# A change to a kernel

A Trainium2 kernel in raw Bass. Each change is traced through the code before it is run; then its result is given, and at the end why.

## The inputs

From the reference program:

~~~python
kernel_name = 'mk_perceiver_d1_seqx_r2_d4f21a'
~~~

The reference program's inputs, by name, type and shape:

~~~text
x: float32 [1, 512, 512]
ctx_768: float32 [1, 8192, 384]
L0_xattn_Wq: float32 [512, 512]
L0_xattn_bq: float32 [512]
L0_xattn_Wk: float32 [384, 512]
L0_xattn_bk: float32 [512]
L0_xattn_Wv: float32 [384, 512]
L0_xattn_bv: float32 [512]
L0_xattn_Wo: float32 [512, 512]
L0_xattn_bo: float32 [512]
L0_attn_Wq: float32 [512, 512]
L0_attn_Wk: float32 [512, 512]
L0_attn_Wv: float32 [512, 512]
L0_attn_Wo: float32 [512, 512]
L0_ffn_gate_w: float32 [512, 8]
L0_ffn_gate_b: float32 [8]
L0_ffn_w1: float32 [8, 512, 2048]
L0_ffn_b1: float32 [8, 2048]
L0_ffn_w2: float32 [8, 2048, 512]
L0_ffn_b2: float32 [8, 512]
~~~

## The kernel

This version passes the check below. Parts that the changes do not touch are left out, as marked.

~~~python
import numpy as np
import concourse.bass as bass
from concourse import mybir
from contextlib import ExitStack
F32 = mybir.dt.float32
F32R = mybir.dt.float32r
I32 = mybir.dt.int32
ALU = mybir.AluOpType
ACT = mybir.ActivationFunctionType
AX = mybir.AxisListType
P = 128
T, C, CK = 512, 512, 384
N = 8192
H, D = 16, 32
NT = T // P
NC = C // P
NK = CK // P
G, HG = NC, P // D
EPS = 1e-5
E, HID = 8, 2048
KB = 512
# ... lines 22 to 24 left out
RING = 4
def bank(ps, i, n=512):
    return ps[:, i * 512:i * 512 + n]
def next_place(nc):
    return (nc.sbuf_base + 31) // 32 * 32
# ... lines 30 to 44 stand in the diff
        for t in tiles:
            dve.bn_stats(self.stats[:, t, :], src[:, t, :]).then_inc(self.stats_done, 1)
        for t in tiles:
            dve.wait_ge(self.stats_done, before * NT + t + 1)
            dve.bn_aggr(self.mv[:, t, :], self.stats[:, t, :]).then_inc(self.mv_done, 1)
    def scalar_roots(self, act, before):
        act.wait_ge(self.mv_done, before * NT + NT)
        act.activation(self.std[:, :], self.mv[:, :, 1], ACT.Sqrt, bias=self.eps[:, 0:1]).then_inc(self.std_done, 1)
    def vector_normalise(self, dve, before, src, dst):
        dve.wait_ge(self.std_done, before + 1)
        dve.reciprocal(self.rstd[:, :], self.std[:, :]).then_inc(self.rstd_done, 1)
        dve.wait_ge(self.rstd_done, before + 1)
        for t in range(NT):
            dve.tensor_scalar(dst[:, t, :], src[:, t, :], self.mv[:, t, 0:1], self.rstd[:, t:t + 1],
                              ALU.subtract, ALU.mult).then_inc(self.xn_done, 1)
# ... lines 60 to 71 left out
    def scalar_keep(self, act, before, dst):
        for k in range(1, NC, 2):
            act.wait_ge(self.turned, before * NC + k + 1)
            act.copy(dst[:, k, :], bank(self.ps, k)).then_inc(self.act_kept, 1)
# ... lines 76 to 82 stand in the diff
        def sb(ctx, name, shape, dt=F32):
            return ctx.enter_context(nc.sbuf_tensor(name, shape, dt))
        def sem(ctx, name):
            return ctx.enter_context(nc.semaphore(name))
        qs = wide[:, :, :].rearrange("p (j g) t -> p j g t", j=HG)
        qf = x1
        wk = [sb(outer, f"wk_{x}", [P, NK, C], F32R) for x in "hl"]
        wv = [sb(outer, f"wv_{x}", [P, NK, C], F32R) for x in "hl"]
        craw = sb(outer, "ctx_raw", [P, NK, KB])
        dacc_at = next_place(nc)
        dacc = sb(outer, "den_acc", [P, G, HG, T])
        ctxT = d["ctxT"].rearrange("(k p) n -> p k n", p=P)
        with ExitStack() as ctx:
            ks_at = next_place(nc)
            ks = sb(ctx, "k_stack", [P, G, HG, KB], F32R)
            khl = [sb(ctx, f"k_split{i}", [P, 2, KB], F32R) for i in range(2)]
# ... lines 99 to 102 left out
            pr = [sb(ctx, f"probs{i}", [P, HG, T]) for i in range(RING - 1)] + [x1]
# ... lines 104 to 124 left out
            with nc.Block() as block:
# ... lines 126 to 140 left out
                    def stack(b, g):
                        sp.wait_ge(kl_kept, b * G + g + 1)
                        for j in range(HG):
                            for half in range(2):
                                sp.dma_start(ks[64 * half:64 * half + 64, g, j, :].bitcast(F32),
                                             khl[g % 2][D * j:D * j + D, :, :].bitcast(F32)).then_inc(k_stacked[g], 16)
# ... lines 147 to 373 left out
                def _(dve):
# ... lines 375 to 410 left out
                    def blocks(it, first=False, last=False):
                        for par in range(2):
                            b = it * 2 + par
                            end = last and par == 1
                            for i in range(U):
# ... lines 416 to 427 left out
                                if c == 2:
# ... lines 429 to 432 left out
                                    else:
                                        if not (first and par == 0 and g == 1):
                                            dve.wait_ge(o_kept, b * G + g - 1)
                                        keep_o(b, g - 1, n - 2)
                    blocks(0, first=True)
                    with dve.Fori(1, NB // 2 - 1) as it:
                        blocks(it)
# ... lines 440 to 453 stand in the diff
        c_in, k_made, v_made, kv_kept, stored = \
            [sem(n) for n in ("g_c_in", "g_k_made", "g_v_made", "g_kv_kept", "g_stored")]
        ctxT = d["ctxT"].rearrange("(k p) n -> p k n", p=P)
# ... lines 457 to 485 left out
            def _(pool):
                pool.memset(even[:, :], 1.0 / N)
            @block.scalar
            def _(act):
                with act.Fori(0, NB) as b:
                    act.wait_ge(stored, b * 32 + 32)
                    for g in range(G):
                        act.wait_ge(k_made, b * G + g + 1)
                        act.activation(kb[:, g, :], bank(ps, g), ACT.Identity, bias=s.bk[:, g:g + 1])\
                           .then_inc(kv_kept, 1)
            @block.vector
            def _(dve):
                with dve.Fori(0, NB) as b:
                    dve.wait_ge(stored, b * 32 + 32)
                    for c in range(CB):
                        dve.wait_ge(v_made, b * CB + c + 1)
                        dve.tensor_copy(vb[:, c, :], bank(ps, 4 + c)).then_inc(kv_kept, 1)
def general_heads(s, d, kT_d, v_d, even, oacc):
    nc, ps = s.nc, s.ps
    o_d, m_d = [nc.dram_tensor(n, (C, T), F32).ap() for n in ("o_d", "mean_d")]
    CLAMP = 10000.0
    NS = N // 512
    with ExitStack() as ctx:
# ... lines 509 to 515 stand in the diff
        own, flag, mx, nmx = sb("g_own", [P, 1]), sb("g_flag", [P, 1]), sb("g_mx", [P, 1]), sb("g_nmx", [P, 1])
        den, rden = sb("g_den", [P, 1]), sb("g_rden", [P, 1])
        mean, om = [eq[:, i * G * T:(i + 1) * G * T].rearrange("p (g t) -> p g t", g=G) for i in range(2)]
# ... lines 519 to 573 left out
            def _(pool):
                pool.memset(mt[:, :], 0.0).then_inc(stored, 32)
            @block.scalar
            def _(act):
                with act.Fori(0, H) as h:
                    with act.Fori(0, NT) as t:
                        r = h * NT + t
                        act.wait_ge(max_done, r + 1)
                        act.activation(sc[:, :], sc[:, :], ACT.Exp, bias=nmx[:, 0:1], accum_out=den[:, 0:1])\
                           .then_inc(e_done, 1)
# ... lines 584 to 621 left out
def general_cross(s, d, oacc):
    nc = s.nc
    kT_d, v_d = nc.dram_tensor("kT_d", (C, N), F32).ap(), nc.dram_tensor("v_d", (N, C), F32).ap()
# ... lines 625 to 631 stand in the diff
            return ctx.enter_context(nc.sbuf_tensor(name, shape, dt))
        def sem(name):
# ... lines 634 to 642 stand in the diff
        wo_in, xb_in = sem("wo_in"), sem("xb_in")
        wide_b = (E * HID // P, E * C // P)
        braw = [sb(f"bias_{i}", [P, n]) for i, n in enumerate(wide_b)]
# ... lines 646 to 654 stand in the diff
                sp.dma_start(wo[:, :, :], d["Wo"].rearrange("(k p) n -> p k n", p=P)).then_inc(wo_in, 16)
                sp.dma_start(bo[:, :], d["bo"].partition_broadcast(P)).then_inc(xb_in, 16)
                sp.dma_start(x[:, :, :], d["x"].rearrange("(t p) c -> p t c", p=P)).then_inc(xb_in, 16)
# ... lines 658 to 669 left out
            def _(pe):
# ... lines 671 to 676 left out
                for g in range(G):
                    pe.wait_ge(o_ready, g + 1)
                    for t in range(NT):
                        last = pe.matmul(bank(ps, 4 + t), on[:, g, t * P:t * P + P], wo[:, g, :],
# ... lines 681 to 691 stand in the diff
                for i in range(2):
                    pool.wait_ge(bias_high, i + 1)
                    pool.tensor_tensor(bl[i][:, :], braw[i][:, :], bh[i][:, :].bitcast(F32), ALU.subtract)\
                        .then_inc(bias_low, 1)
            @block.vector
            def _(dve):
                for g in range(G):
                    dve.wait_ge(den_made, g + 1)
# ... lines 700 to 721 stand in the diff
                    act.wait_ge(div_done, g + 1)
                    act.activation(on[:, g, :], on[:, g, :], ACT.Identity, bias=s.bv[:, g:g + 1])\
                       .then_inc(o_ready, 1)
# ... lines 725 to 737 stand in the diff
        loaded, o_ready, y_made, out_sum = [sem(n) for n in ("f_loaded", "o_ready", "y_made", "out_sum")]
        with nc.Block() as block:
            @block.sync
            def _(sp):
                sp.dma_start(wo[:, :, :], d["Wo"].rearrange("(k p) n -> p k n", p=P)).then_inc(loaded, 16)
                sp.dma_start(bo[:, :], d["bo"].partition_broadcast(P)).then_inc(loaded, 16)
                sp.dma_start(x[:, :, :], d["x"].rearrange("(t p) c -> p t c", p=P)).then_inc(loaded, 16)
# ... lines 745 to 754 left out
            def _(dve):
                for t in range(NT):
                    dve.wait_ge(y_made, t + 1)
                    dve.wait_ge(out_sum, t + 1)
                    dve.tensor_tensor(x_out[:, t, :], x[:, t, :], bank(ps, t), ALU.add)
            @block.scalar
            def _(act):
                for g in range(G):
                    act.activation(oacc[:, g, :], oacc[:, g, :], ACT.Identity, bias=s.bv[:, g:g + 1])\
                       .then_inc(o_ready, 1)
            @block.gpsimd
            def _(pool):
# ... lines 767 to 773 stand in the diff
            return ctx.enter_context(nc.sbuf_tensor(name, shape, dt))
# ... lines 775 to 798 stand in the diff
        tot = sum(width)
# ... lines 800 to 814 stand in the diff
                for half, part in enumerate((qh, ql)):
                    src = part[D * j:D * j + D, g:g + 2, :].bitcast(F32).rearrange("p g t -> p (g t)")
                    eng.dma_start(qs[64 * half:64 * half + 64, j, g:g + 2, :].bitcast(F32)
                                  .rearrange("p g t -> p (g t)"),
                                  src.unsqueeze(1).broadcast_to([D, 2, 2 * T])).then_inc(q_in[g // 2], 16)
        def stack_k(eng, g):
            eng.wait_ge(kl_done, g + 2)
            for j in range(HG):
                for half in range(2):
                    eng.dma_start(ks[64 * half:64 * half + 64, j, g:g + 2, :].bitcast(F32)
                                  .rearrange("p g t -> p (g t)"),
                                  khl[D * j:D * j + D, :, g:g + 2, :].bitcast(F32)
                                  .rearrange("p s g t -> p s (g t)")).then_inc(k_in[g // 2], 16)
# ... lines 828 to 834 stand in the diff
                    for i in range(2):
                        if g == 0:
                            pe.wait_ge(wl_done, i + 1)
# ... lines 838 to 844 left out
                for t in range(NT):
                    pe.wait_ge((ql_done, kl_done)[t % 2], t // 2 + 1)
                    for k in range(NC):
                        for m, (a, b) in enumerate(parts):
                            last = pe.matmul(bank(ps, t), xnT[b][:, k, t * P:t * P + P], (wh, wl)[a][2][:, k, :],
                                             start=(k == 0 and m == 0), stop=(k == NC - 1 and m == 2))
# ... lines 851 to 858 stand in the diff
                       .then_inc(xl_kept, 1)
                for g in range(G):
                    dve.wait_ge(proj, 2 * g + 1)
# ... lines 862 to 866 left out
                    dve.tensor_tensor(ql[:, g, :], qf[:, g, :], qh[:, g, :].bitcast(F32), ALU.subtract)\
                       .then_inc(ql_done, 1)
                    dve.wait_ge(k_step, g + 1)
                    dve.tensor_tensor(khl[:, 1, g, :], bank(ps, 2 * g + 1), khl[:, 0, g, :].bitcast(F32),
# ... lines 871 to 882 stand in the diff
                    act.wait_ge(proj, 2 * g + 2)
                    act.copy(khl[:, 0, g, :], bank(ps, 2 * g + 1)).then_inc(k_step, 1)
                for t in range(NT):
                    act.wait_ge(proj, 2 * G + t + 1)
# ... lines 887 to 892 stand in the diff
            def _(pool):
                for i in range(3):
                    pool.wait_ge(wh_done, i + 1)
                    pool.tensor_tensor(wl[i][:, :, :], w[i][:, :, :], wh[i][:, :, :].bitcast(F32), ALU.subtract)\
                        .then_inc(wl_done, 1)
# ... lines 898 to 911 stand in the diff
                stack_q(sp, 2)
                stack_k(sp, 2)
            @block.tensor
            def _(pe):
                def scores(h):
# ... lines 917 to 924 left out
                def turn(h):
# ... lines 926 to 930 left out
                    for c in range(NT):
                        for t in range(c, NT):
                            at = 1536 + tfirst[c] + (t - c) * P
# ... lines 934 to 966 left out
            def _(dve):
                def finish(h):
                    dve.wait_ge(e_done, h * NT + NT)
                    dve.reciprocal(rden[:, h, :], den[:, h, :]).then_inc(r_done, 1)
                    dve.wait_ge(r_done, h + 1)
                    for t in (0, 1, 3):
                        p = sc[h % SR][:, kept[t]:kept[t] + width[t]]
                        dve.tensor_scalar(p, p, rden[:, h, t:t + 1], None, ALU.mult).then_inc(n_done, 1)
# ... lines 975 to 1005 left out
                keep_o(G - 1)
                for t in range(NT):
# ... lines 1008 to 1014 stand in the diff
                    g, j = h // HG, h % HG
                    act.wait_ge(t_made, h + 1)
                    if h >= 2 * HG and h % HG == 0:
                        act.wait_ge(o_made, h // HG - 1)
# ... lines 1019 to 1021 left out
                for h in range(H):
                    act.wait_ge(nm_done, h + 1)
                    for t in range(NT):
                        p = sc[h % SR][:, kept[t]:kept[t] + width[t]]
                        act.activation(p, p, ACT.Exp, bias=nmx[:, h, t:t + 1],
                                       accum_out=den[:, h, t:t + 1]).then_inc(e_done, 1)
# ... lines 1028 to 1031 left out
            def _(pool):
                def scale(h):
# ... lines 1034 to 1037 left out
                for h in range(H):
                    if h >= SR:
                        pool.wait_ge(m_done, (h - SR + 1) * NT)
                    pool.tensor_scalar(bias[h % SR][:, :], strip[:, :], 2.0 ** (-8.0 / H * (h + 1)), None, ALU.mult)\
                        .then_inc(bias_done, 1)
                    if h >= 2:
                        scale(h - 2)
                scale(H - 2)
                scale(H - 1)
NEG = -3.0e38
def feed_forward(s, d, x, out):
    nc, ps = s.nc, s.ps
    HC = HID // 512
    TILES = T // P + E
    with ExitStack() as ctx:
        def sb(name, shape, dt=F32):
            return ctx.enter_context(nc.sbuf_tensor(name, shape, dt))
        def sem(name):
            return ctx.enter_context(nc.semaphore(name))
# ... lines 1057 to 1068 left out
        wh = [sb(f"wsplit_h{i}", [P, 4, 512], F32R) for i in range(HC)]
        wl = [sb(f"wsplit_l{i}", [P, 4, 512], F32R) for i in range(HC)]
        wh_done, wl_done, w2_used, h_made = [sem(n) for n in ("wh_done", "wl_done", "w2_used", "h_made")]
# ... lines 1072 to 1085 left out
        with ExitStack() as rc:
            def rb(name, shape, dt=F32):
                return rc.enter_context(nc.sbuf_tensor(name, shape, dt))
# ... lines 1089 to 1107 left out
            step, lg_made, shifted, exped, rank_made, oh_ready, put_done, slots_made, cleared = \
                [rc.enter_context(nc.semaphore(n)) for n in ("r_step", "lg_made", "shifted", "exped", "rank_made",
# ... lines 1110 to 1164 left out
                def _(pool):
                    pool.memset(brow[:, :].bitcast(F32), 0.0)
                    pool.memset(pick[:, :].bitcast(F32), 0.0).then_inc(cleared, 1)
                    pool.wait_ge(cleared, 1)
                    pool.memset(pick[0:2, :].bitcast(F32), 1.0)
# ... lines 1170 to 1256 left out
        with ExitStack() as ec:
            def eb(name, shape, dt=F32):
                return ec.enter_context(nc.sbuf_tensor(name, shape, dt))
            def esem(name):
                return ec.enter_context(nc.semaphore(name))
# ... lines 1262 to 1445 left out
DEN_MIN, DEN_MAX = 1e-6, 1e20
def layer(nc, d, out):
    s = Stage()
    s.nc = nc
    with ExitStack() as ctx:
        def sb(name, shape, dt=F32):
            return ctx.enter_context(nc.sbuf_tensor(name, shape, dt))
        s.ps = ctx.enter_context(nc.psum_tensor("psum", [P, 4096], F32))
        s.ident = sb("ident", [P, P])
        s.cols = sb("cols", [P, 12])
        s.bq, s.bk, s.bv = s.cols[:, 0:4], s.cols[:, 4:8], s.cols[:, 8:12]
        s.eps = sb("eps", [P, 1])
        s.ones = sb("ones", [P, P])
# ... lines 1459 to 1464 stand in the diff
        wide = attention.enter_context(nc.sbuf_tensor("wide", [P, 16, 512], F32R))
        s.w = [nc.alloc_sbuf_tensor_at(f"w{n}_s", [P, NC, C], F32, offset=s.wide_at + 4 * i * NC * C)
               for i, n in enumerate("qkvo")]
        s.w_loaded = ctx.enter_context(nc.semaphore("s_loaded"))
# ... lines 1469 to 1480 stand in the diff
    import concourse.bacc as bacc
    from concourse.bass_utils import run_bass_kernel_spmd
    f = lambda n: np.asarray(inputs[n])
    col = lambda a: np.ascontiguousarray(a.reshape(-1, P).T)
    arrays = {
# ... lines 1486 to 1498 left out
        "iota_m": np.arange(P, dtype=np.float32) - P,
        "token": np.arange(1, T + 1, dtype=np.float32).reshape(NT, P).T.copy(),
        "marks": P * np.arange(T // P + 9, dtype=np.float32),
# ... lines 1502 to 1507 stand in the diff
    d = {n: nc.dram_tensor("in_" + n, a.shape, mybir.dt.from_np(a.dtype), kind="ExternalInput").ap()
         for n, a in arrays.items()}
    out = nc.dram_tensor("out", (T, C), F32, kind="ExternalOutput").ap()
# ... lines 1511 to 1513 left out
~~~

## The check

Each version is built for the chip and then run in the instruction-level simulator with its race detector on. The run must end, and the outputs must be finite and agree with the reference within bounds. A version can fail by a data race, a semaphore race, a deadlock, NaN or inf, wrong values, a read of memory that it has not written, or a refusal by the build. The simulator fills memory that was never written with NaN and refuses most reads of bytes that still belong to an earlier tile.

## Change 1, to the kernel above

~~~diff
--- before.py
+++ after.py
@@ -30,15 +30,15 @@
 class Stage:
     pass
 class LayerNorm:
-    def __init__(self, s, ctx):
+    def __init__(self, s, ctx, name="ln"):
         nc = s.nc
         self.ps, self.eps, self.ident = s.ps, s.eps, s.ident
         self.stats, self.mv, self.std, self.rstd = \
-            [ctx.enter_context(nc.sbuf_tensor("ln_" + n, shape, F32))
+            [ctx.enter_context(nc.sbuf_tensor(name + "_" + n, shape, F32))
              for n, shape in (("stats", [P, NT, 6]), ("mv", [P, NT, 2]), ("std", [P, NT]), ("rstd", [P, NT]))]
         (self.stats_done, self.mv_done, self.std_done, self.rstd_done, self.xn_done, self.turned, self.dve_kept,
          self.act_kept) = \
-            [ctx.enter_context(nc.semaphore("ln_" + n))
+            [ctx.enter_context(nc.semaphore(name + "_" + n))
              for n in ("stats_done", "mv_done", "std_done", "rstd_done", "xn_done", "turned", "dve_kept", "act_kept")]
     def vector_moments(self, dve, before, src, tile=None):
         tiles = range(NT) if tile is None else (tile,)
@@ -76,7 +76,7 @@
     def wait_kept(self, eng, before):
         eng.wait_ge(self.dve_kept, (before + 1) * NC // 2)
         eng.wait_ge(self.act_kept, (before + 1) * NC // 2)
-def cross_attention(s, d, wide, oacc, x1, bad):
+def cross_attention(s, d, wide, oacc, x1):
     nc, ps = s.nc, s.ps
     outer = ExitStack()
     with outer:
@@ -440,14 +440,22 @@
                     blocks(NB // 2 - 1, last=True)
                     dve.wait_ge(o_kept, NB * G - 1)
                     keep_o(NB - 1, G - 1, NB * U)
-        test_and_output(s, d, oacc, dacc, x1, bad)
+        test_and_output(s, d, oacc, dacc, x1)
+def again(s, name):
+    s.general.append(s.nc.alloc_semaphore(name))
+    return s.general[-1]
+def clear_general(s):
+    s.nc.all_engine_barrier()
+    s.nc.clear_and_free_semaphores(s.general)
+    s.general = []
+    s.nc.all_engine_barrier()
 def general_keys_values(s, d, kT_d, v_d, even):
     nc, ps = s.nc, s.ps
     with ExitStack() as ctx:
         def sb(name, shape, dt=F32):
             return ctx.enter_context(nc.sbuf_tensor(name, shape, dt))
         def sem(name):
-            return ctx.enter_context(nc.semaphore(name))
+            return again(s, name)
         wk, wv = sb("g_wk", [P, NK, C]), sb("g_wv", [P, NK, C])
         cx = sb("g_ctx", [P, NK, KB])
         kb, vb = sb("g_k", [P, G, KB]), sb("g_v", [P, CB, C])
@@ -509,7 +517,7 @@
         def sb(name, shape, dt=F32):
             return ctx.enter_context(nc.sbuf_tensor(name, shape, dt))
         def sem(name):
-            return ctx.enter_context(nc.semaphore(name))
+            return again(s, name)
         q, k, v = sb("g_qh", [D, P]), sb("g_kh", [D, N]), sb("g_vh", [P, N // P, D])
         sc, eq, pT = sb("g_sc", [P, N]), sb("g_eq", [P, N]), sb("g_pT", [P, N // P, P])
         ot, mt = sb("g_ot", [D, P]), sb("g_mt", [D, P])
@@ -625,7 +633,14 @@
     with nc.sbuf_tensor("g_even", [P, P], F32) as even:
         general_keys_values(s, d, kT_d, v_d, even)
         general_heads(s, d, kT_d, v_d, even, oacc)
-def test_and_output(s, d, oacc, dacc, x_out, bad):
+def sums(act, s, layer, g, junk, den, rden, o, junk_free):
+    at = (layer * G + g) * 3
+    for i, (src, scale) in enumerate(((den, 1.0), (rden, 1.0), (o, 0.0))):
+        if 3 * g + i:
+            act.wait_ge(junk_free, 3 * g + i)
+        act.activation(junk[:, :], src, ACT.Copy, scale=scale, accum_out=s.sums[:, at + i:at + i + 1])\
+           .then_inc(junk_free, 1)
+def test_and_output(s, d, oacc, dacc, x_out):
     nc, ps = s.nc, s.ps
     with ExitStack() as ctx:
         def sb(name, shape, dt=F32):
@@ -634,9 +649,7 @@
             return ctx.enter_context(nc.semaphore(name))
         rden = sb("rden", [P, G, T])
         on = sb("o_divided", [P, G, T])
-        low = sb("low", [P, G, T])
-        mid = sb("mid", [P, G, T])
-        okm = sb("ok_min", [P, 1])
+        junk = sb("junk", [P, T])
         wo = sb("wo_t", [P, NC, C])
         bo = sb("bo_t", [P, C])
         x = sb("x_t", [P, NT, C])
@@ -646,9 +659,8 @@
         bh = [sb(f"bias_h{i}", [P, n], F32R) for i, n in enumerate(wide_b)]
         bl = [sb(f"bias_l{i}", [P, n], F32R) for i, n in enumerate(wide_b)]
         bias_in, bias_high, bias_low = sem("bias_in"), sem("bias_high"), sem("bias_low")
-        den_made, rec_done, div_done, o_ready, low_done, mid_done, min_done, sum_made, y_made, out_sum = \
-            [sem(n) for n in ("den_made", "rec_done", "div_done", "o_ready_t", "low_done", "mid_done",
-                              "min_done", "sum_made", "y_made_t", "out_sum_t")]
+        den_made, rec_done, div_done, o_ready, y_made, out_sum, junk_free = \
+            [sem(n) for n in ("den_made", "rec_done", "div_done", "o_ready_t", "y_made_t", "out_sum_t", "junk_free")]
         with nc.Block() as block:
             @block.sync
             def _(sp):
@@ -681,11 +693,8 @@
                                          start=(g == 0), stop=(g == G - 1))
                         if g == G - 1:
                             last.then_inc(y_made, 1)
-                pe.wait_ge(min_done, 1)
-                pe.matmul(ps[:, 0:1], s.ones[:, :], okm[:, :], start=True, stop=True).then_inc(sum_made, 1)
             @block.gpsimd
             def _(pool):
-                pool.tensor_scalar(mid[:, :, :], oacc[:, :, :], 0.0, 0.0, ALU.mult, ALU.is_equal).then_inc(mid_done, 1)
                 pool.wait_ge(xb_in, 32)
                 for t in range(NT):
                     pool.tensor_tensor(x[:, t, :], x[:, t, :], bo[:, :], ALU.add).then_inc(out_sum, 1)
@@ -700,22 +709,10 @@
                     dve.reciprocal(rden[:, g, :], bank(ps, g)).then_inc(rec_done, 1)
                     dve.wait_ge(rec_done, g + 1)
                     dve.tensor_tensor(on[:, g, :], oacc[:, g, :], rden[:, g, :], ALU.mult).then_inc(div_done, 1)
-                for g in range(G):
-                    dve.tensor_scalar(low[:, g, :], bank(ps, g), DEN_MIN, None, ALU.is_ge).then_inc(low_done, 1)
-                for g in range(G):
-                    dve.wait_ge(low_done, g + 1)
-                    dve.scalar_tensor_tensor(low[:, g, :], bank(ps, g), DEN_MAX, low[:, g, :], ALU.is_le,
-                                             ALU.mult).then_inc(low_done, 1)
-                dve.wait_ge(low_done, 2 * G)
-                dve.wait_ge(mid_done, 1)
-                dve.tensor_tensor_reduce(out=low[:, :, :], in0=low[:, :, :], in1=mid[:, :, :], scale=1.0, scalar=2.0,
-                                         op0=ALU.add, op1=ALU.min, accum_out=okm[:, :]).then_inc(min_done, 1)
                 for t in range(NT):
                     dve.wait_ge(y_made, t + 1)
                     dve.wait_ge(out_sum, t + 1)
                     dve.tensor_tensor(x_out[:, t, :], x[:, t, :], bank(ps, 4 + t), ALU.add)
-                dve.wait_ge(sum_made, 1)
-                dve.tensor_scalar(bad[:, :], ps[:, 0:1], 2.0 * P, None, ALU.is_lt)
             @block.scalar
             def _(act):
                 for g in range(G):
@@ -725,13 +722,15 @@
                 act.wait_ge(bias_in, 32)
                 for i in range(2):
                     act.copy(bh[i][:, :], braw[i][:, :]).then_inc(bias_high, 1)
+                for g in range(G):
+                    sums(act, s, 0, g, junk, bank(ps, g), rden[:, g, :], oacc[:, g, :], junk_free)
 def cross_output(s, d, oacc, x_out):
     nc, ps = s.nc, s.ps
     with ExitStack() as ctx:
         def sb(name, shape, dt=F32):
             return ctx.enter_context(nc.sbuf_tensor(name, shape, dt))
         def sem(name):
-            return ctx.enter_context(nc.semaphore(name))
+            return again(s, name)
         wo = sb("wo_x", [P, NC, C])
         bo = sb("bo_x", [P, C])
         x = sb("x_again", [P, NT, C])
@@ -767,7 +766,7 @@
                 pool.wait_ge(loaded, 48)
                 for t in range(NT):
                     pool.tensor_tensor(x[:, t, :], x[:, t, :], bo[:, :], ALU.add).then_inc(out_sum, 1)
-def self_attention(s, d, x, x_out):
+def self_attention(s, d, x, x_out, bad):
     nc, ps = s.nc, s.ps
     with ExitStack() as ctx:
         def sb(name, shape, dt=F32):
@@ -775,24 +774,264 @@
         def sem(name):
             return ctx.enter_context(nc.semaphore(name))
         w = s.w
-        strip = sb("strip", [P, T])
+        WIDTH = [T - P * c for c in range(NT)]
+        TOT = sum(WIDTH)
+        COL = (0, 512, 1024, 896)
         qs = sb("q_stack_s", [P, HG, G, T], F32R)
         ks = sb("k_stack_s", [P, HG, G, T], F32R)
         v = sb("v_s", [P, NT, C])
         qh, ql = sb("qh_s", [P, G, T], F32R), sb("ql_s", [P, G, T], F32R)
         khl = sb("khl_s", [P, 2, G, T], F32R)
+        xn_at = next_place(nc)
+        xn = sb("xn2", [P, NT, C])
+        qf = nc.alloc_sbuf_tensor_at("qf_s", [P, G, T], F32, offset=xn_at)
+        early_at = next_place(nc)
+        xnT = [sb(f"xnT2_{i}", [P, NC, T], F32R) for i in "hl"]
+        wh = [sb(f"w{n}_high", [P, NC, C], F32R) for n in "qkv"]
+        wl = [nc.alloc_sbuf_tensor_at(f"w{n}_low", [P, NC, C], F32R, offset=s.wide_at + 4 * i * NC * C)
+              for i, n in enumerate("qkv")]
+        pr = [nc.alloc_sbuf_tensor_at(f"probs_s{i}", [P, HG, TOT], F32, offset=early_at + 4 * i * HG * TOT)
+              for i in range(2)]
+        oT, rden, junk = sb("oT", [P, G, T]), [sb(f"rden_s{i}", [P, T]) for i in range(2)], sb("junk_s", [P, T])
+        causal = sb("causal", [P, 3, P])
+        okm, fine, limit = sb("ok_min", [P, 1]), sb("fine", [P, 6 * G]), sb("limit", [P, 6 * G])
+        (wh_done, wl_done, xh_kept, xl_kept, proj, q_step, k_step, ql_done, kl_done, v_kept, alibi_in, causal_in) = \
+            [sem(n) for n in ("wh_done_s", "wl_done_s", "xh_kept", "xl_kept", "s_proj", "q_step", "k_step_s",
+                              "ql_done_s", "kl_done_s", "v_kept_s", "alibi_in", "causal_in")]
+        q_in = [sem(f"q_in{g}") for g in range(G // 2)]
+        k_in = [sem(f"k_in{g}") for g in range(G // 2)]
+        (s_made, e_done, masked, den_made, o_made, r_done, o_kept, y_made, x_done, junk_free, min_done, fine_done,
+         sum_made) = \
+            [sem(n) for n in ("s_made", "e_done", "masked", "den_made_s", "o_made_s", "r_done", "o_kept_s", "y_made_s",
+                              "x_done_s", "junk_free_s", "min_done", "fine_done", "sum_made")]
+        def stack_q(eng, g):
+            eng.wait_ge(ql_done, g + 2)
+            for j in range(HG):
+                for first, part, copies in ((32, qh, 2), (96, ql, 1)):
+                    src = part[D * j:D * j + D, g:g + 2, :].bitcast(F32).rearrange("p g t -> p (g t)")
+                    if copies > 1:
+                        src = src.unsqueeze(1).broadcast_to([D, copies, 2 * T])
+                    eng.dma_start(qs[first:first + D * copies, j, g:g + 2, :].bitcast(F32)
+                                  .rearrange("p g t -> p (g t)"), src).then_inc(q_in[g // 2], 16)
+        def stack_k(eng, g):
+            eng.wait_ge(kl_done, g + 2)
+            for j in range(HG):
+                for first, parts in ((32, slice(0, 2)), (96, slice(0, 1))):
+                    n = parts.stop
+                    eng.dma_start(ks[first:first + D * n, j, g:g + 2, :].bitcast(F32)
+                                  .rearrange("p g t -> p (g t)"),
+                                  khl[D * j:D * j + D, parts, g:g + 2, :].bitcast(F32)
+                                  .rearrange("p s g t -> p s (g t)")).then_inc(k_in[g // 2], 16)
+        with nc.Block() as block:
+            @block.sync
+            def _(sp):
+                sp.dma_start(causal[:, :, :], d["causal"]).then_inc(causal_in, 16)
+                sp.dma_start(limit[:, :], d["limit"].partition_broadcast(P)).then_inc(causal_in, 16)
+                stack_q(sp, 0)
+                stack_q(sp, 2)
+                stack_k(sp, 2)
+            @block.gpsimd
+            def _(pool):
+                for rows, stack in (("alibi_q", qs), ("alibi_k", ks)):
+                    pool.dma_start(stack[0:32, :, :, :], d[rows]).then_inc(alibi_in, 16)
+                pool.wait_ge(s.ln.xn_done, 2 * NT)
+                for i in range(3):
+                    pool.wait_ge(wh_done, i + 1)
+                    pool.tensor_tensor(wl[i][:, :, :], w[i][:, :, :], wh[i][:, :, :].bitcast(F32), ALU.subtract)\
+                        .then_inc(wl_done, 1)
+                stack_k(pool, 0)
+            @block.tensor
+            def _(pe):
+                s.ln.tensor_turn(pe, 1, xn)
+                pe.wait_ge(xl_kept, NC)
+                parts = ((0, 0), (0, 1), (1, 0))
+                def project(g):
+                    for i in range(2):
+                        n = 0
+                        for a, b in parts:
+                            if g == 0 and a == 1:
+                                pe.wait_ge(wl_done, i + 1)
+                            for k in range(NC):
+                                last = pe.matmul(bank(ps, 2 * g + i), (wh, wl)[a][i][:, k, g * P:g * P + P],
+                                                 xnT[b][:, k, :], start=(n == 0), stop=(n == 3 * NC - 1))
+                                n += 1
+                        last.then_inc(proj, 1)
+                pe.wait_ge(wh_done, 2)
+                project(0)
+                project(1)
+                pe.wait_ge(wl_done, 3)
+                for t in range(NT):
+                    pe.wait_ge((ql_done, kl_done)[t % 2], t // 2 + 1)
+                    for k in range(NC):
+                        for m, (a, b) in enumerate(parts):
+                            last = pe.matmul(bank(ps, t), xnT[b][:, k, t * P:t * P + P], (wh, wl)[a][2][:, k, :],
+                                             start=(k == 0 and m == 0), stop=(k == NC - 1 and m == 2))
+                    last.then_inc(proj, 1)
+                project(2)
+                project(3)
+                def scores(h):
+                    if h % (2 * HG) == 0:
+                        pe.wait_ge(q_in[h // (2 * HG)], 128)
+                        pe.wait_ge(k_in[h // (2 * HG)], 128)
+                    if h >= 2:
+                        pe.wait_ge(e_done, h - 1)
+                    for c in range(NT):
+                        at = 1536 * (h % 2) + COL[c]
+                        last = pe.matmul(ps[:, at:at + WIDTH[c]], ks[:, h % HG, h // HG, c * P:c * P + P],
+                                         qs[:, h % HG, h // HG, c * P:T], start=True, stop=True)
+                    last.then_inc(s_made, 1)
+                def over_keys(g, out, stationary):
+                    for c in range(NT):
+                        for j in range(HG):
+                            h = g * HG + j
+                            at = COL[c]
+                            last = pe.matmul(ps[D * j:D * j + D, out * 512 + c * P:out * 512 + T], stationary(c, h),
+                                             pr[g % 2][:, j, at:at + WIDTH[c]], start=(c == 0), stop=(c == NT - 1),
+                                             tile_position=(0, D * j), skip_group_check=True)
+                    return last
+                def weighted(g):
+                    pe.wait_ge(e_done, g * HG + HG)
+                    if g:
+                        pe.wait_ge(o_kept, g)
+                        pe.wait_ge(junk_free, 3 * g - 2)
+                    over_keys(g, 7, lambda c, h: s.ones[:, 0:D]).then_inc(den_made, 1)
+                    over_keys(g, 6, lambda c, h: v[:, c, h * D:h * D + D]).then_inc(o_made, 1)
+                pe.wait_ge(alibi_in, 32)
+                pe.wait_ge(v_kept, NT)
+                scores(0)
+                pe.wait_ge(ql_done, 3)
+                pe.wait_ge(kl_done, 3)
+                scores(1)
+                pe.wait_ge(ql_done, G)
+                pe.wait_ge(kl_done, G)
+                for h in range(H):
+                    if h + 2 < H:
+                        scores(h + 2)
+                    if h and h % HG == 0:
+                        weighted(h // HG - 1)
+                weighted(G - 1)
+                for g in range(G):
+                    pe.wait_ge(o_kept, g + 1)
+                    for t in range(NT):
+                        last = pe.matmul(bank(ps, t), oT[:, g, t * P:t * P + P], w[3][:, g, :],
+                                         start=(g == 0), stop=(g == G - 1))
+                        if g == G - 1:
+                            last.then_inc(y_made, 1)
+                pe.wait_ge(min_done, 1)
+                pe.matmul(ps[:, 4 * 512:4 * 512 + 1], s.ones[:, :], okm[:, :], start=True, stop=True)\
+                  .then_inc(sum_made, 1)
+            @block.vector
+            def _(dve):
+                s.ln.vector_moments(dve, 1, x)
+                s.ln.vector_normalise(dve, 1, x, xn)
+                for k in range(NC):
+                    dve.wait_ge(xh_kept, k + 1)
+                    dve.tensor_tensor(xnT[1][:, k, :], bank(ps, k), xnT[0][:, k, :].bitcast(F32), ALU.subtract)\
+                       .then_inc(xl_kept, 1)
+                for g in range(G):
+                    n = 2 * g + (NT if g >= 2 else 0)
+                    dve.wait_ge(proj, n + 1)
+                    dve.tensor_scalar(qf[:, g, :], bank(ps, 2 * g), float(D) ** -0.5, None, ALU.mult)\
+                       .then_inc(q_step, 1)
+                    dve.wait_ge(q_step, 2 * g + 1)
+                    dve.tensor_copy(qh[:, g, :], qf[:, g, :]).then_inc(q_step, 1)
+                    dve.wait_ge(q_step, 2 * g + 2)
+                    dve.tensor_tensor(ql[:, g, :], qf[:, g, :], qh[:, g, :].bitcast(F32), ALU.subtract)\
+                       .then_inc(ql_done, 1)
+                    dve.wait_ge(k_step, g + 1)
+                    dve.tensor_tensor(khl[:, 1, g, :], bank(ps, 2 * g + 1), khl[:, 0, g, :].bitcast(F32),
+                                      ALU.subtract).then_inc(kl_done, 1)
+                def finish(g):
+                    dve.wait_ge(den_made, g + 1)
+                    if g >= 2:
+                        dve.wait_ge(junk_free, 3 * (g - 2) + 2)
+                    dve.reciprocal(rden[g % 2][:, :], bank(ps, 7)).then_inc(r_done, 1)
+                    dve.wait_ge(r_done, g + 1)
+                    dve.wait_ge(o_made, g + 1)
+                    dve.tensor_tensor(oT[:, g, :], bank(ps, 6), rden[g % 2][:, :], ALU.mult).then_inc(o_kept, 1)
+                dve.wait_ge(causal_in, 32)
+                for h in range(H):
+                    dve.wait_ge(s_made, h + 1)
+                    at = 1536 * (h % 2)
+                    starts = ps[:, at:at + TOT].rearrange("p (a b) -> p a b", b=P)[:, 0:9:4, :]
+                    rest = ps[:, at + COL[3]:at + COL[3] + P]
+                    dve.tensor_tensor(starts, starts, causal[:, :, :], ALU.add)
+                    dve.tensor_tensor(rest, rest, causal[:, 0, :], ALU.add).then_inc(masked, 1)
+                    if h % HG == 1 and h > HG:
+                        finish(h // HG - 1)
+                finish(G - 1)
+                for t in range(NT):
+                    dve.wait_ge(y_made, t + 1)
+                    dve.tensor_tensor(x_out[:, t, :], x[:, t, :], bank(ps, t), ALU.add).then_inc(x_done, 1)
+                    dve.wait_ge(x_done, t + 1)
+                    s.ln.vector_moments(dve, 2, x_out, t)
+                    if t == 0:
+                        dve.wait_ge(junk_free, 3 * G)
+                        dve.tensor_tensor(fine[:, :], s.sums[:, :], limit[:, :], ALU.is_le).then_inc(fine_done, 1)
+                        dve.wait_ge(fine_done, 1)
+                        dve.tensor_reduce(okm[:, :], fine[:, :], AX.X, ALU.min).then_inc(min_done, 1)
+                dve.wait_ge(sum_made, 1)
+                dve.tensor_scalar(bad[:, :], ps[:, 4 * 512:4 * 512 + 1], float(P), None, ALU.is_lt)
+            @block.scalar
+            def _(act):
+                act.wait_ge(s.w_loaded, 64)
+                act.copy(wh[0][:, :, :], w[0][:, :, :]).then_inc(wh_done, 1)
+                s.ln.scalar_roots(act, 1)
+                act.copy(wh[1][:, :, :], w[1][:, :, :]).then_inc(wh_done, 1)
+                for k in range(NC):
+                    act.wait_ge(s.ln.turned, NC + k + 1)
+                    act.copy(xnT[0][:, k, :], bank(ps, k)).then_inc(xh_kept, 1)
+                act.copy(wh[2][:, :, :], w[2][:, :, :]).then_inc(wh_done, 1)
+                for g in range(2):
+                    act.wait_ge(proj, 2 * g + 2)
+                    act.copy(khl[:, 0, g, :], bank(ps, 2 * g + 1)).then_inc(k_step, 1)
+                for t in range(NT):
+                    act.wait_ge(proj, 4 + t + 1)
+                    act.copy(v[:, t, :], bank(ps, t)).then_inc(v_kept, 1)
+                for g in range(2, G):
+                    act.wait_ge(proj, NT + 2 * g + 2)
+                    act.copy(khl[:, 0, g, :], bank(ps, 2 * g + 1)).then_inc(k_step, 1)
+                def test(g):
+                    act.wait_ge(r_done, g + 1)
+                    act.wait_ge(o_kept, g + 1)
+                    sums(act, s, 1, g, junk, bank(ps, 7), rden[g % 2][:, :], oT[:, g, :], junk_free)
+                for h in range(H):
+                    act.wait_ge(masked, h + 1)
+                    if h >= 2 * HG:
+                        act.wait_ge(o_made, h // HG - 1)
+                    act.activation(pr[h // HG % 2][:, h % HG, :], ps[:, 1536 * (h % 2):1536 * (h % 2) + TOT], ACT.Exp)\
+                       .then_inc(e_done, 1)
+                    if h % HG == 2 and h > HG:
+                        test(h // HG - 1)
+                test(G - 1)
+def general_self(s, d, x, x_out):
+    nc, ps = s.nc, s.ps
+    with ExitStack() as ctx:
+        def sb(name, shape, dt=F32):
+            return ctx.enter_context(nc.sbuf_tensor(name, shape, dt))
+        def sem(name):
+            return again(s, name)
+        w = s.w
+        ln = LayerNorm(s, ctx, "lng")
+        w_again = sem("Gw_again")
+        strip = sb("Gstrip", [P, T])
+        qs = sb("Gq_stack_s", [P, HG, G, T], F32R)
+        ks = sb("Gk_stack_s", [P, HG, G, T], F32R)
+        v = sb("Gv_s", [P, NT, C])
+        qh, ql = sb("Gqh_s", [P, G, T], F32R), sb("Gql_s", [P, G, T], F32R)
+        khl = sb("Gkhl_s", [P, 2, G, T], F32R)
         early = ctx.enter_context(ExitStack())
         def eb(name, shape, dt=F32):
             return early.enter_context(nc.sbuf_tensor(name, shape, dt))
         xn_at = next_place(nc)
-        xn = eb("xn2", [P, NT, C])
-        qf = nc.alloc_sbuf_tensor_at("qf_s", [P, G, T], F32, offset=xn_at)
-        xnT = [eb(f"xnT2_{i}", [P, NC, T], F32R) for i in "hl"]
-        wh = [eb(f"w{n}_high", [P, NC, C], F32R) for n in "qkv"]
-        wl = [nc.alloc_sbuf_tensor_at(f"w{n}_low", [P, NC, C], F32R, offset=s.wide_at + 4 * i * NC * C)
+        xn = eb("Gxn2", [P, NT, C])
+        qf = nc.alloc_sbuf_tensor_at("Gqf_s", [P, G, T], F32, offset=xn_at)
+        xnT = [eb(f"GxnT2_{i}", [P, NC, T], F32R) for i in "hl"]
+        wh = [eb(f"Gw{n}_high", [P, NC, C], F32R) for n in "qkv"]
+        wl = [nc.alloc_sbuf_tensor_at(f"Gw{n}_low", [P, NC, C], F32R, offset=s.wide_at + 4 * i * NC * C)
               for i, n in enumerate("qkv")]
-        wh_done, wl_done, xh_kept, xl_kept = [sem(n) for n in ("wh_done_s", "wl_done_s", "xh_kept", "xl_kept")]
-        strip_in = sem("strip_in")
+        wh_done, wl_done, xh_kept, xl_kept = [sem("G" + n) for n in ("wh_done_s", "wl_done_s", "xh_kept", "xl_kept")]
+        strip_in = sem("Gstrip_in")
         first = [0, P, 512, 1024]
         width = [P * (t + 1) for t in range(NT)]
         kept = [sum(width[:t]) for t in range(NT)]
@@ -800,15 +1039,15 @@
         tfirst = [0, 1024, 512, 512 + 256]
         twidth = [T - P * c for c in range(NT)]
         tkept = [sum(twidth[:c]) for c in range(NT)]
-        proj = sem("s_proj")
-        q_step, k_step, ql_done, kl_done = [sem(n) for n in ("q_step", "k_step_s", "ql_done", "kl_done_s")]
-        v_kept = sem("v_kept_s")
-        q_in = [sem(f"q_in{g}") for g in range(G // 2)]
-        k_in = [sem(f"k_in{g}") for g in range(G // 2)]
+        proj = sem("Gs_proj")
+        q_step, k_step, ql_done, kl_done = [sem("G" + n) for n in ("q_step", "k_step_s", "ql_done", "kl_done_s")]
+        v_kept = sem("Gv_kept_s")
+        q_in = [sem(f"Gq_in{g}") for g in range(G // 2)]
+        k_in = [sem(f"Gk_in{g}") for g in range(G // 2)]
         bias_done, s_made, m_done, nm_done, e_done, r_done, n_done, np_done = \
-            [sem(n) for n in ("bias_done", "s_made", "m_done", "nm_done", "e_done", "r_done", "n_done", "np_done")]
+            [sem("G" + n) for n in ("bias_done", "s_made", "m_done", "nm_done", "e_done", "r_done", "n_done", "np_done")]
         t_made, t_kept_a, t_kept_d, o_made, o_kept, y_made, x_done = \
-            [sem(n) for n in ("t_made", "t_kept_a", "t_kept_d", "o_made_s", "o_kept_s", "y_made_s", "x_done_s")]
+            [sem("G" + n) for n in ("t_made", "t_kept_a", "t_kept_d", "o_made_s", "o_kept_s", "y_made_s", "x_done_s")]
         def stack_q(eng, g):
             eng.wait_ge(ql_done, g + 2)
             for j in range(HG):
@@ -828,7 +1067,7 @@
         with nc.Block() as block:
             @block.tensor
             def _(pe):
-                s.ln.tensor_turn(pe, 1, xn)
+                ln.tensor_turn(pe, 0, xn)
                 pe.wait_ge(xl_kept, NC)
                 parts = ((0, 0), (0, 1), (1, 0))
                 for g in range(G):
@@ -851,8 +1090,8 @@
                     last.then_inc(proj, 1)
             @block.vector
             def _(dve):
-                s.ln.vector_moments(dve, 1, x)
-                s.ln.vector_normalise(dve, 1, x, xn)
+                ln.vector_moments(dve, 0, x)
+                ln.vector_normalise(dve, 0, x, xn)
                 for k in range(NC):
                     dve.wait_ge(xh_kept, k + 1)
                     dve.tensor_tensor(xnT[1][:, k, :], bank(ps, k), xnT[0][:, k, :].bitcast(F32), ALU.subtract)\
@@ -871,12 +1110,12 @@
                                       ALU.subtract).then_inc(kl_done, 1)
             @block.scalar
             def _(act):
-                act.wait_ge(s.w_loaded, 64)
+                act.wait_ge(w_again, 64)
                 act.copy(wh[0][:, :, :], w[0][:, :, :]).then_inc(wh_done, 1)
-                s.ln.scalar_roots(act, 1)
+                ln.scalar_roots(act, 0)
                 act.copy(wh[1][:, :, :], w[1][:, :, :]).then_inc(wh_done, 1)
                 for k in range(NC):
-                    act.wait_ge(s.ln.turned, NC + k + 1)
+                    act.wait_ge(ln.turned, k + 1)
                     act.copy(xnT[0][:, k, :], bank(ps, k)).then_inc(xh_kept, 1)
                 act.copy(wh[2][:, :, :], w[2][:, :, :]).then_inc(wh_done, 1)
                 for g in range(G):
@@ -887,6 +1126,9 @@
                     act.copy(v[:, t, :], bank(ps, t)).then_inc(v_kept, 1)
             @block.sync
             def _(sp):
+                for i, n in enumerate("qkvo"):
+                    sp.dma_start(w[i][:, :, :],
+                                 d[f"W{n}T_s"].rearrange("(k p) n -> p k n", p=P)).then_inc(w_again, 16)
                 sp.dma_start(strip[:, :], d["strip"]).then_inc(strip_in, 16)
                 stack_q(sp, 0)
             @block.gpsimd
@@ -898,14 +1140,14 @@
                 stack_k(pool, 0)
         early.close()
         SR = 4
-        sc = [sb(f"scores{i}", [P, tot]) for i in range(SR)]
-        pT = [nc.alloc_sbuf_tensor_at("probsT0", [P, HG, tot], F32, offset=s.wide_at), sb("probsT1", [P, HG, tot])]
-        bias = [sb(f"bias{i}", [P, T]) for i in range(SR)]
-        mx = sb("mx", [P, H, NT])
-        nmx = sb("nmx", [P, H, NT])
-        den = sb("den", [P, H, NT])
-        rden = sb("rden_s", [P, H, NT])
-        oT = sb("oT", [P, G, T])
+        sc = [sb(f"Gscores{i}", [P, tot]) for i in range(SR)]
+        pT = [nc.alloc_sbuf_tensor_at("GprobsT0", [P, HG, tot], F32, offset=s.wide_at), sb("GprobsT1", [P, HG, tot])]
+        bias = [sb(f"Gbias{i}", [P, T]) for i in range(SR)]
+        mx = sb("Gmx", [P, H, NT])
+        nmx = sb("Gnmx", [P, H, NT])
+        den = sb("Gden", [P, H, NT])
+        rden = sb("Grden_s", [P, H, NT])
+        oT = sb("GoT", [P, G, T])
         with nc.Block() as block:
             @block.sync
             def _(sp):
@@ -1008,7 +1250,9 @@
                     dve.wait_ge(y_made, t + 1)
                     dve.tensor_tensor(x_out[:, t, :], x[:, t, :], bank(ps, t), ALU.add).then_inc(x_done, 1)
                     dve.wait_ge(x_done, t + 1)
-                    s.ln.vector_moments(dve, 2, x_out, t)
+                    ln.vector_moments(dve, 1, x_out, t)
+                dve.wait_ge(ln.mv_done, 2 * NT)
+                dve.tensor_copy(s.ln.mv[:, :, :], ln.mv[:, :, :])
             @block.scalar
             def _(act):
                 def keep(h):
@@ -1459,6 +1703,8 @@
         s.ln = LayerNorm(s, ctx)
         x1 = sb("x1", [P, NT, C])
         bad = sb("bad", [P, 1], I32)
+        s.general = []
+        s.sums = sb("sums_tested", [P, 6 * G])
         d["qT_d"] = nc.dram_tensor("qT_d", (C, T), F32).ap()
         attention = ctx.enter_context(ExitStack())
         s.wide_at = next_place(nc)
@@ -1469,12 +1715,16 @@
         s.b1_d, s.b2_d = [nc.dram_tensor(n, (2, E, m), F32).ap() for n, m in (("b1_d", HID), ("b2_d", C))]
         s.bias_out = ctx.enter_context(nc.semaphore("bias_out"))
         with nc.sbuf_tensor("o_acc", [P, G, T], F32) as oacc:
-            cross_attention(s, d, wide, oacc, x1, bad)
-            is_bad = nc.values_load(bad[0:1, 0:1], min_val=0, max_val=1)
-            with nc.If(is_bad > 0):
+            cross_attention(s, d, wide, oacc, x1)
+        self_attention(s, d, x1, x1, bad)
+        is_bad = nc.values_load(bad[0:1, 0:1], min_val=0, max_val=1)
+        with nc.If(is_bad > 0):
+            with nc.sbuf_tensor("o_acc_g", [P, G, T], F32) as oacc:
                 general_cross(s, d, oacc)
                 cross_output(s, d, oacc, x1)
-        self_attention(s, d, x1, x1)
+            clear_general(s)
+            general_self(s, d, x1, x1)
+            clear_general(s)
         attention.close()
         feed_forward(s, d, x1, out)
 def kernel(**inputs):
@@ -1502,6 +1752,18 @@
     }
     for n in "qkvo":
         arrays[f"W{n}T_s"] = np.ascontiguousarray(f(f"L0_attn_W{n}").T)
+    slope = np.exp2(-8.0 / H * (np.arange(H) + 1)).astype(np.float32)
+    cut = lambda a: (a.view(np.uint32) & np.uint32(0xffff0000)).view(np.float32)
+    thirds = [cut(slope)]
+    thirds.append(cut(slope - thirds[0]))
+    thirds.append(slope - thirds[0] - thirds[1])
+    rows = np.stack(thirds)[:, :, None] * np.ones((1, 1, T), np.float32)
+    at = np.broadcast_to(np.arange(T, dtype=np.float32), (3, H, T))
+    for name, top, low in (("alibi_q", rows, -at), ("alibi_k", at, rows)):
+        both = np.concatenate([top, low, np.zeros((26, H, T), np.float32)])
+        arrays[name] = np.ascontiguousarray(both.reshape(32, G, HG, T).transpose(0, 2, 1, 3))
+    arrays["causal"] = np.ascontiguousarray(np.broadcast_to(np.tril(np.full((P, P), -1e30, np.float32), -1)[:, None], (P, 3, P)))
+    arrays["limit"] = np.array([[1e20, 1e6, 0.0]] * G + [[1e37, 1e25, 0.0]] * G, np.float32).reshape(-1)
     dist = np.arange(P)[:, None] + (T - P) - np.arange(T)[None, :]
     arrays["strip"] = np.where(dist >= 0, -dist, NEG).astype(np.float32)
     nc = bacc.Bacc("TRN2", target_bir_lowering=False, num_devices=1, dynamic_dma_scratch_size=8192)
~~~

### Trace

**1. Hunks, in order.**
- `LayerNorm` gains a name prefix for its buffers and semaphores.
- `cross_attention` loses `bad`.
- `again` and `clear_general` put general-path semaphores on a list that is cleared inside the `If`.
- `sums` makes three ACT accumulations per group into `s.sums` (24 columns).
- `test_and_output` drops `low`, `mid`, `okm`, their semaphores and the sum matmul, and adds `junk` and `junk_free`.
- `self_attention` is new: transposed scores, PSUM banks 0-7, `pr` laid over `xnT`/`wh`, alibi rows 0-31 of the stacks, and the fallback test.
- `general_self` is the old body under G names, with its own `ln`.
- `layer` moves the `If` after self attention.
- `kernel` adds `alibi_q`, `alibi_k`, `causal` and `limit`.

**2. `test_and_output`.** ACT's new `sums` reads `bank(ps, g)`, `rden` and `oacc`. Could that collide with DVE's reciprocal in bank g? ACT has already run `act.wait_ge(div_done, g + 1)` up to 4, and DVE's division follows `rec_done`. PE writes and DVE reads only banks 4-7 afterwards. The removed `min_done` and `sum_made` lose both their waits and their increments. Columns: `(layer * G + g) * 3 + i` ends at (4+3)*3+2 = 23, within 24. `junk` is rewritten only after `junk_free` reaches 3g+i. Closed.

**3. Space in self attention.**
- Persistent: ident 512, cols 64, eps 32, ones 512, ln 192, x1 8192, bad 32, sums 96, wide 32768, giving 42400 bytes.
- Local: qs and ks 65536, v 8192, qh/ql 16384, khl 16384, xn 8192, xnT 16384, wh 24576, oT 8192, rden 4096, junk 2048, causal 1536, small ones 224, giving 171744.
- The total is 214144. With 224 KiB active and a scratch of 8192, 221184 remain. It fits, with about 7000 bytes to spare.

**4. The `pr` overlay.** Each `pr` is 4\*1280\*4 = 20480 bytes, two make 40960; `xnT` plus `wh` is 16384+24576 = 40960, so `oT` is untouched. First write: Exp h=0 waits `masked` 1, which follows `s_made` 1 on `scores(0)`. PE issues that after `project(3)`, and the Trainium skill's TensorE page says matmuls complete in program order, so every read of `xnT` and `wh` is over. Pool's reads of `wh` ended before `wl_done` 3, which PE waited for.

**5. Projections.** `proj` values: g0 gives 1, 2; g1 gives 3, 4; v gives 5-8; g2 gives 9, 10; g3 gives 11, 12. DVE waits 1, 3, 9, 11. ACT waits 2, 4, then 5-8, then `NT + 2 * g + 2` = 10, 12. They agree. The v matmuls reuse banks 0-3 after `ql_done` 1, `kl_done` 1, `ql_done` 2, `kl_done` 2, the last readers of each bank. `project(2)` and `project(3)` use the idle banks 4-7. Pool's `xn_done` wait is 8, and two norms give 8.

**6. Stacks.** q rows 32-95 receive (d, copy) order, row 32+2d+copy; k receives (d, s), so the pairs are qh·kh and qh·kl, and rows 96-127 give ql·kh. Each stack call makes 8 DMAs, 128 counts, as `scores` waits. Alibi: `pool.dma_start(stack[0:32, :, :, :], d[rows])` goes from fp32 to float32r. Is that legal? The skill's DMA page ties casting DMAs to GpSimd, and this is that queue. Rows are 3+3+26 = 32 and the product is slope·(k−q). `alibi_in` reaches 32 before the first score.

**7. Scores and mask.** Even h covers columns 0-1279, odd h 1536-2815. Blocks: 0-511, 512-895, 1024-1279, and c=3 at 896-1023, with no hole. Bank 1 takes two `start=True` groups, but each is one matmul; clearing bits leaves data. `scores(0)` follows `v_kept` 4. `scores(1)` uses banks 3-5 after `ql_done` and `kl_done` 3. `starts` takes blocks 0, 4, 8 and `rest` starts at 896: the four diagonal blocks. The strict lower triangle marks key above query, which is right for keys on partitions. Does `masked` on `rest` cover `starts`, which has no increment? The skill's TensorE page calls ACT and DVE queues strict FIFO; a small doubt stays.

**8. Ring.** `scores(h)` waits `e_done` h−1, so Exp h−2 has left the same banks. Trip h=2: waits 1. Trip h=8: `e_done` 7, then `q_in[1]`. Trip h=15: 14. For `pr`, h=8 waits `o_made` 1 and h=12 waits 2, after `weighted(0)` and `weighted(1)`. Deadlock? `weighted(1)` comes after `scores(10)`, which needs Exp 8, which needs only `o_made` 1, issued at PE h=4. DVE's `finish(0)` at h=5 needs `den_made` 1, which PE reaches after `scores(6)`, needing `e_done` 5. ACT's `test(0)` at h=6 follows. No cycle appears.

**9. Banks 6 and 7.** `weighted(0)` follows `ql_done` and `kl_done` 4. `weighted(g)` waits `o_kept` g and `junk_free` 3g−2: 1, 4, 7, exactly the den read of group g−1. The reciprocal into `rden[g % 2]` waits `junk_free` 2 for g=2 and 5 for g=3, the rden reads. ACT reads bank 7 after `o_kept`, so DVE has left it. Within a bank the groups lie in separate quadrants; c=0 starts all 512 columns, and later c add to the right part.

**10. Output and verdict value.** `bank(ps, t)` is rewritten after `weighted(3)` has waited `e_done` 16. `min_done` comes from DVE at t=0, after `junk_free` 12. PE writes bank 4, which nobody reads then. `bad` is sum < 128. `limit` is [den 1e20, rden 1e6, 0] and then the layer 1 set, matching the column order; a finite `o` gives 0 ≤ 0. On ordinary inputs `bad` is 0. `x_out` equals `x` in place, with the same tile index, and moments wait `x_done`.

**11. The `If`.** If not taken, only its build counts. G names are distinct from the closed scopes. `x1` is rebuilt by `cross_output` before `general_self`, W is reloaded under `w_again` 64, and `s.ln.mv` is copied back. `lng_` semaphores stay scoped rather than on the list; what scope exit does is not shown. Several inner lines are left out.

**12. Weighing.** No certain fault was met. The riskiest new access is Exp's write to `pr` over `xnT` and `wh`, closed by `act.wait_ge(masked, h + 1)` behind `s_made`. What remains is builder acceptance of the strided PSUM slice, the fp32r DMA and the semaphore clearing in the `If`. The forecast is a pass.

Verdict before the run: it passes the check (chance of passing: 74 in 100).

### Result

The version passed the check. It also gave the right result on a Trainium2 chip.

## Why change 1 passed

A near version produced NaN or inf:

~~~text
NonfiniteError: dt.float32@psum_set:[[4096, 128], [1, 1280]]_acted has 248 nonfinite elements, 0.1513671875%
~~~

From that version to this one (the hunks that bear on the fault; 7 others are left out):

~~~diff
--- before.py
+++ after.py
@@ -883,5 +891,5 @@
                     return last
                 def weighted(g):
-                    pe.wait_ge(masked, g * HG + HG)
+                    pe.wait_ge(e_done, g * HG + HG)
                     if g:
                         pe.wait_ge(o_kept, g)
@@ -944,10 +952,10 @@
                 dve.wait_ge(causal_in, 32)
                 for h in range(H):
-                    dve.wait_ge(e_done, h + 1)
-                    p = pr[h // HG % 2][:, h % HG, :]
-                    wide_p = p.rearrange("p (a b) -> p a b", b=128)[:, 0:9:4, :]
-                    rest = p[:, COL[3]:COL[3] + P]
-                    dve.scalar_tensor_tensor(wide_p, wide_p, BIG, causal[:, :, :], ALU.min, ALU.mult)
-                    dve.scalar_tensor_tensor(rest, rest, BIG, causal[:, 0, :], ALU.min, ALU.mult).then_inc(masked, 1)
+                    dve.wait_ge(s_made, h + 1)
+                    at = 1536 * (h % 2)
+                    starts = ps[:, at:at + TOT].rearrange("p (a b) -> p a b", b=P)[:, 0:9:4, :]
+                    rest = ps[:, at + COL[3]:at + COL[3] + P]
+                    dve.tensor_tensor(starts, starts, causal[:, :, :], ALU.add)
+                    dve.tensor_tensor(rest, rest, causal[:, 0, :], ALU.add).then_inc(masked, 1)
                     if h % HG == 1 and h > HG:
                         finish(h // HG - 1)
@@ -989,5 +997,5 @@
                     sums(act, s, 1, g, junk, bank(ps, 7), rden[g % 2][:, :], oT[:, g, :], junk_free)
                 for h in range(H):
-                    act.wait_ge(s_made, h + 1)
+                    act.wait_ge(masked, h + 1)
                     if h >= 2 * HG:
                         act.wait_ge(o_made, h // HG - 1)
@@ -1281,5 +1289,4 @@
                 scale(H - 2)
                 scale(H - 1)
-BIG = 3.0e38
 NEG = -3.0e38
 def feed_forward(s, d, x, out):
@@ -1753,5 +1763,5 @@
         both = np.concatenate([top, low, np.zeros((26, H, T), np.float32)])
         arrays[name] = np.ascontiguousarray(both.reshape(32, G, HG, T).transpose(0, 2, 1, 3))
-    arrays["causal"] = np.ascontiguousarray(np.broadcast_to(np.triu(np.ones((P, P), np.float32))[:, None], (P, 3, P)))
+    arrays["causal"] = np.ascontiguousarray(np.broadcast_to(np.tril(np.full((P, P), -1e30, np.float32), -1)[:, None], (P, 3, P)))
     arrays["limit"] = np.array([[1e20, 1e6, 0.0]] * G + [[1e37, 1e25, 0.0]] * G, np.float32).reshape(-1)
     dist = np.arange(P)[:, None] + (T - P) - np.arange(T)[None, :]
~~~

The risk is Exp without a row maximum. Scores include slope·(k−q). In a diagonal block, keys above the query reach k−q = 127. For the first head the slope is 2^(-0.5), about 0.707, so the bias alone is about 89.8. fp32 exp overflows near 88.7, so these entries can become inf.

This version adds -1e30 in PSUM first: `dve.tensor_tensor(starts, starts, causal[:, :, :], ALU.add)`, and the same for `rest`. ACT then holds back with `act.wait_ge(masked, h + 1)`. Exp therefore sees either a huge negative number, giving 0, or k ≤ q, where the bias is at most 0.

The near version ran Exp after only `s_made`, then cleaned up with `ALU.min` against `BIG` and a multiply by a 0/1 triangle. Its message names an activated PSUM operand of 128 by 1280 elements, exactly `TOT` columns, with 248 nonfinite: 248/163840 = 0.1513671875%. That ties it to this Exp; the head is not named, and head 0 is likely. The rule that a nonfinite result of an activation fails comes from the check and the message. That an overflow is possible follows from the code. In head 0 the bias alone passes 88.7 only at k−q = 126 and 127, 12 entries over the four diagonal blocks, so the rest of the 248 would need q·k as well. The clamp would likely have given finite results on a chip (not run).

Moving the mask keeps the order intact: `weighted` now waits `e_done`, since Exp is the last writer of `pr`.

The trace in hindsight. The forecast was right, but the deciding range argument is missing. Step 7 checks the mask's position and sign, and step 4 the wait on `masked`; no step asks whether an unmasked Exp would overflow.

Step 8 has two false phrases. "e_done 7, then q_in[1]": `scores` waits `q_in[1]` and `k_in[1]` before `e_done` 7. "needs only `o_made` 1": Exp 8 also waits `masked` 9, which DVE issues after `finish(0)`, and ACT runs `test(0)` earlier. No cycle results. Step 5 also misnames the `ql_done` subtractions as last readers of banks 0 and 2: they read `qf` and `qh`, and the last read of those banks is the scaling into `qf`, which the subtractions follow through `q_step`, so the waits still cover it.

The run settles that the build accepts the strided PSUM slice and the fp32 to float32r DMA, and that the space fits. Step 5's `xn_done` total of 8 rested partly on left-out lines, and the unmarked first add in step 7 on a FIFO argument. The fallback's execution is not shown.

To carry over. When a causal softmax drops the row maximum and adds a position bias, compute the largest exponent among the entries to be masked, and check that the mask lands before Exp rather than after it.
